# A change to a kernel

A Trainium2 kernel in Tile for eight cores. Each change is traced through the code before it is run; then its result is given, and at the end why.

## The inputs

From the reference program:

~~~python
kernel_name = 'mk_adj_ffn_d1_adj_r2_e09bed'
~~~

The reference program's inputs, by name, type and shape, before any split over the cores:

~~~text
x: bfloat16 [128, 128, 256]
adj: bfloat16 [128, 128]
L0_gnn_Wq: bfloat16 [256, 256]
L0_gnn_bq: bfloat16 [256]
L0_gnn_Wk: bfloat16 [256, 256]
L0_gnn_bk: bfloat16 [256]
L0_gnn_Wv: bfloat16 [256, 256]
L0_gnn_bv: bfloat16 [256]
L0_gnn_Wo: bfloat16 [256, 256]
L0_gnn_bo: bfloat16 [256]
L0_ffn_Wg: bfloat16 [256, 8]
L0_ffn_bg: bfloat16 [8]
L0_ffn_W1: bfloat16 [8, 256, 384]
L0_ffn_b1: bfloat16 [8, 384]
L0_ffn_W2: bfloat16 [8, 384, 256]
L0_ffn_b2: bfloat16 [8, 256]
~~~

## The kernel

This version passes the check below.

~~~python
import numpy as np
import concourse.bass as bass
from concourse import mybir
BF = mybir.dt.bfloat16
HF = mybir.dt.float16
F32 = mybir.dt.float32
I32 = mybir.dt.int32
U32 = mybir.dt.uint32
ALU = mybir.AluOpType
AF = mybir.ActivationFunctionType
AX = mybir.AxisListType
NB, D, NE, HID = 16, 256, 8, 384
SCALE = float(1.0 / np.sqrt(32.0))
DEN_SCALE = 2.0 ** -14
NSEG = 2
TPS = NB // NSEG
CAP = TPS * 128
BS = 256
NBLK = (2 * CAP - NE) // BS + NE
CAPS = CAP + BS
ROWS = NE * CAPS + BS
def input_shard_spec():
    return {"x": (("core_a", "core_b", "hbm"), None, None)}
def kernel(tc, ins, outs):
    import contextlib
    nc = tc.nc
    out = outs[0]
    g = lambda n: ins["L0_" + n]
    with contextlib.ExitStack() as st:
        st.enter_context(nc.allow_low_precision(reason="integer-valued indices and counts"))
        cst = st.enter_context(tc.sbuf_pool(name="cst", bufs=1))
        wk = st.enter_context(tc.sbuf_pool(name="wk", bufs=2))
        fk = st.enter_context(tc.sbuf_pool(name="fk", bufs=3))
        ast = st.enter_context(contextlib.ExitStack())
        pa = ast.enter_context(tc.psum_pool(name="pa", bufs=1))
        psc = pa.tile([128, 4, 2, 2, 128], F32, name="psc")
        pq = [pa.tile([128, 512], F32, name=f"pq{i}") for i in range(2)]
        pxp = pa.tile([128, 2, D], F32, name="pxp")
        ptp = pa.tile([128, 2, 512], HF, name="ptp")
        prr = pq[1][:, 256:512]
        x_sb = cst.tile([128, NB, D], BF, name="x_sb")
        wq = cst.tile([128, 2, D], BF, name="wq")
        wkk = cst.tile([128, 2, D], BF, name="wkk")
        wv = cst.tile([128, 2, D], BF, name="wv")
        wo = cst.tile([128, 2, D], BF, name="wo")
        wg = cst.tile([128, 2, NE], BF, name="wg")
        w1 = cst.tile([128, NE * 2 * HID], BF, name="w1")
        w2 = cst.tile([128, NE * 3 * D], BF, name="w2")
        adj = cst.tile([128, 128], BF, name="adj")
        brow = cst.tile([8, 128], BF, name="brow")
        b1r = cst.tile([NE, HID], BF, name="b1r")
        bo_row = cst.tile([1, D], BF, name="bo_row")
        bg_row = cst.tile([128, NE], BF, name="bg_row")
        xr = ins["x"].rearrange("b t d -> t b d")
        nc.sync.dma_start(out=x_sb[:, 0:2, :], in_=xr[:, 0:2, :])
        nc.scalar.dma_start(out=wq[:], in_=g("gnn_Wq").rearrange("(c p) n -> p c n", p=128))
        nc.sync.dma_start(out=x_sb[:, 2:4, :], in_=xr[:, 2:4, :])
        nc.scalar.dma_start(out=wkk[:], in_=g("gnn_Wk").rearrange("(c p) n -> p c n", p=128))
        nc.sync.dma_start(out=brow[0:2, :], in_=g("gnn_bq").rearrange("(c p) -> c p", p=128))
        nc.sync.dma_start(out=brow[2:4, :], in_=g("gnn_bk").rearrange("(c p) -> c p", p=128))
        nc.sync.dma_start(out=brow[4:6, :], in_=g("gnn_bv").rearrange("(c p) -> c p", p=128))
        nc.scalar.dma_start(out=adj[:], in_=ins["adj"][:, :])
        nc.scalar.dma_start(out=wv[:], in_=g("gnn_Wv").rearrange("(c p) n -> p c n", p=128))
        nc.scalar.dma_start(out=wo[:], in_=g("gnn_Wo").rearrange("(c p) n -> p c n", p=128))
        nc.sync.dma_start(out=bo_row[:], in_=g("gnn_bo").rearrange("(o n) -> o n", o=1))
        nc.sync.dma_start(out=wg[:], in_=g("ffn_Wg").rearrange("(c p) n -> p c n", p=128))
        nc.gpsimd.dma_start(out=bg_row[:], in_=g("ffn_bg").rearrange("(o n) -> o n", o=1).to_broadcast([128, NE]))
        nc.sync.dma_start(out=x_sb[:, 4:8, :], in_=xr[:, 4:8, :])
        nc.sync.dma_start(out=b1r[:], in_=g("ffn_b1")[:, :])
        for k in range(2, 4):
            nc.sync.dma_start(out=x_sb[:, 4 * k:4 * k + 4, :], in_=xr[:, 4 * k:4 * k + 4, :])
        b2all = cst.tile([128, NE * D], BF, name="b2all")
        zt = cst.tile([128, 2 * D], HF, name="zt")
        nc.vector.memset(zt[:].bitcast(F32), 0.0)
        zin = zt[:].rearrange("p (a d) -> p a d", a=2)
        xg = [nc.dram_tensor(f"xg{s}", (ROWS, D), HF) for s in range(NSEG)]
        yg = [nc.dram_tensor(f"yg{s}", (NBLK * BS, D), HF) for s in range(NSEG)]
        def late_loads(dep):
            nc.gpsimd.tensor_copy(w1[:, 0:1], dep)
            nc.gpsimd.tensor_copy(w2[:, 0:1], dep)
            nc.gpsimd.tensor_copy(b2all[:, 0:1], dep)
            for s in range(NSEG):
                nc.sync.dma_start(out=xg[s][NE * CAPS:ROWS, :].rearrange("(p a) d -> p a d", a=2), in_=zin)
            nc.sync.dma_start(out=w1[:].rearrange("p (e c n) -> p e c n", e=NE, c=2), in_=g("ffn_W1").rearrange("e (c p) n -> p e c n", p=128))
            nc.sync.dma_start(out=w2[:].rearrange("p (e c n) -> p e c n", e=NE, c=3), in_=g("ffn_W2").rearrange("e (c p) n -> p e c n", p=128))
            nc.sync.dma_start(out=b2all[:], in_=g("ffn_b2").rearrange("(o e) n -> o (e n)", o=1).to_broadcast([128, NE * D]))
        idh = cst.tile([128, 128], HF, name="idh")
        idb = cst.tile([128, 128], BF, name="idb")
        nc.gpsimd.memset(idb[:], 1.0)
        nc.gpsimd.affine_select(out=idb[:], in_=idb[:], pattern=[[-1, 128]], compare_op=ALU.is_equal,
                                fill=0.0, base=0, channel_multiplier=1)
        nc.vector.tensor_copy(idh[:], idb[:])
        mhalf = cst.tile([128, 4], F32, name="mhalf")
        nc.gpsimd.memset(mhalf[:], -0.5)
        row1 = cst.tile([128, 128], HF, name="row1")
        nc.gpsimd.memset(row1[:], 0.0)
        nc.gpsimd.memset(row1[0:1, :], 1.0)
        bo_f = cst.tile([128, D], HF, name="bo_f")
        nc.gpsimd.memset(bo_f[:], 0.0)
        mb = cst.tile([128, 128], BF, name="mb")
        big = 1e9 / SCALE
        nc.vector.tensor_scalar(out=mb[:], in0=adj[:], scalar1=big, scalar2=-big, op0=ALU.mult, op1=ALU.add)
        ones_h = cst.tile([128, 128], HF, name="ones_h")
        nc.gpsimd.memset(ones_h[:], 1.0)
        tri = cst.tile([128, 128], HF, name="tri")
        nc.gpsimd.affine_select(out=tri[:], in_=ones_h[:], pattern=[[1, 128]], compare_op=ALU.is_gt,
                                fill=0.0, base=0, channel_multiplier=-1)
        iota_e = cst.tile([128, NE], F32, name="iota_e")
        iota_i = cst.tile([128, 64], I32, name="iota_i")
        nc.gpsimd.iota(iota_i[:, 0:NE], pattern=[[1, NE]], base=0, channel_multiplier=0)
        nc.vector.tensor_copy(iota_e[:], iota_i[:, 0:NE])
        iota_b = cst.tile([128, NBLK], F32, name="iota_b")
        nc.gpsimd.iota(iota_i[:, 8:8 + NBLK], pattern=[[1, NBLK]], base=0, channel_multiplier=0)
        nc.vector.tensor_copy(iota_b[:], iota_i[:, 8:8 + NBLK])
        iota_p = cst.tile([128, 1], F32, name="iota_p")
        nc.gpsimd.iota(iota_i[:, 40:41], pattern=[[1, 1]], base=0, channel_multiplier=1)
        nc.vector.tensor_copy(iota_p[:], iota_i[:, 40:41])
        ebase = cst.tile([128, NE], F32, name="ebase")
        nc.vector.tensor_scalar(out=ebase[:], in0=iota_e[:], scalar1=float(CAPS), scalar2=None, op0=ALU.mult)
        b256 = cst.tile([128, NBLK], F32, name="b256")
        nc.vector.tensor_scalar(out=b256[:], in0=iota_b[:], scalar1=float(BS), scalar2=None, op0=ALU.mult)
        i256 = cst.tile([128, CAP // BS], F32, name="i256")
        nc.vector.tensor_scalar(out=i256[:], in0=iota_b[:, 0:CAP // BS], scalar1=float(BS), scalar2=None, op0=ALU.mult)
        le8 = cst.tile([128, NE, NE], F32, name="le8")
        nc.vector.tensor_tensor(out=le8[:], in0=iota_e[:].unsqueeze(1).to_broadcast([128, NE, NE]),
                                in1=iota_e[:].unsqueeze(2).to_broadcast([128, NE, NE]), op=ALU.is_le)
        bT = cst.tile([128, 8], F32, name="bT")
        tb = ptp[:, 0, :].bitcast(BF)
        nc.tensor.transpose(tb[:, 0:6], brow[0:6, :], idb[0:6, 0:6])
        nc.vector.tensor_copy(bT[:, 0:6], tb[:, 0:6])
        bvT = cst.tile([128, 2], BF, name="bvT")
        nc.vector.tensor_copy(bvT[:], tb[:, 4:6])
        pb = pq[0]
        for c in range(2):
            nc.tensor.matmul(pb[0:1, 0:D], bvT[:, c:c + 1], wo[:, c, :], start=(c == 0), stop=(c == 1))
        nc.vector.tensor_tensor(out=bo_f[0:1, :], in0=pb[0:1, 0:D], in1=bo_row[:], op=ALU.add)
        x1 = cst.tile([128, NB, D], F32, name="x1")
        oh = cst.tile([128, NB, 2, NE], HF, name="oh")
        posi = cst.tile([128, NB, 2], I32, name="posi")
        gidx = cst.tile([128, NB, 2], I32, name="gidx")
        gt = cst.tile([128, NB, 2], F32, name="gt")
        mxs = cst.tile([128, NB, 8], F32, name="mxs")
        xn = cst.tile([128, NB, D], HF, name="xn")
        v = cst.tile([128, 8, 8, 33], HF, name="v")
        nc.gpsimd.memset(v[:, :, :, 32:33], DEN_SCALE)
        def rstd(mv, n, nm):
            rs = wk.tile([128, n], F32, name="rs" + nm)
            ve = wk.tile([128, n], F32, name="ve" + nm)
            nc.vector.tensor_scalar(out=ve[:], in0=mv[:, :, 1], scalar1=1e-5, scalar2=None, op0=ALU.add)
            nc.gpsimd.tensor_tensor(out=rs[:], in0=ve[:], in1=mhalf[:, 0:n], op=ALU.pow)
            return rs
        def ln1(q):
            stt = wk.tile([128, 4, 6], F32, name="stta")
            mv = wk.tile([128, 4, 2], F32, name="mva")
            for j in range(4):
                nc.vector.bn_stats(out=stt[:, j, :], in_=x_sb[:, 4 * q + j, :])
                nc.vector.bn_aggr(out=mv[:, j, :], in_=stt[:, j, :])
            rs = rstd(mv, 4, "a")
            for j in range(4):
                nc.vector.tensor_scalar(out=xn[:, 4 * q + j, :], in0=x_sb[:, 4 * q + j, :], scalar1=mv[:, j, 0:1],
                                        scalar2=rs[:, j:j + 1], op0=ALU.subtract, op1=ALU.mult)
        tpc = [0]
        def tpslot():
            tpc[0] ^= 1
            return ptp[:, tpc[0], :]
        qkv = {}
        pqc = [0]
        def qkv_group(q):
            xnT = wk.tile([128, 2, 512], HF, name="xnT")
            qT = wk.tile([128, 2, 512], HF, name="qT")
            kT = wk.tile([128, 2, 512], HF, name="kT")
            qkv[q] = (qT, kT)
            def tr():
                for c in range(2):
                    tp = tpslot()
                    for j in range(4):
                        nc.tensor.transpose(tp[:, 128 * j:128 * j + 128], xn[:, 4 * q + j, 128 * c:128 * c + 128], idh[:])
                    nc.vector.tensor_copy(xnT[:, c, :], tp)
            def proj_qk(w, dst, b0):
                for c in range(2):
                    for k in range(2):
                        nc.tensor.matmul(pq[0][:], w[:, k, 128 * c:128 * c + 128], xnT[:, k, :], start=(k == 0), stop=(k == 1))
                    nc.scalar.activation(dst[:, c, :], pq[0][:], AF.Identity, bias=bT[:, b0 + c:b0 + c + 1])
            def proj_v():
                for j in range(4):
                    po = pq[1][:, 0:256]
                    for k in range(2):
                        nc.tensor.matmul(po, xnT[:, k, 128 * j:128 * j + 128], wv[:, k, :],
                                         start=(k == 0), stop=(k == 1), skip_group_check=True)
                    nc.scalar.copy(v[:, 4 * (q % 2) + j, :, 0:32], po.rearrange("p (h d) -> p h d", h=8))
            return [tr, lambda: proj_qk(wq, qT, 0), lambda: proj_qk(wkk, kT, 2), proj_v]
        Es = {}
        def scores(n):
            qT, kT = qkv[n // 4]
            t0, hb = 128 * (n % 4), n % 2
            for r in range(4):
                nc.tensor.matmul(psc[:, r, hb], mb[:], idb[:].unsqueeze(1).to_broadcast([128, 2, 128]),
                                 start=True, stop=False, skip_group_check=True)
            for c in range(2):
                for r in range(4):
                    nc.tensor.matmul(psc[:, r, hb, c, :], kT[32 * r:32 * r + 32, c, t0:t0 + 128],
                                     qT[32 * r:32 * r + 32, c, t0:t0 + 128], start=False,
                                     stop=(c == 1), skip_group_check=True)
            E_ = wk.tile([128, 4, 2, 128], BF, name="E_", bufs=3)
            nc.scalar.activation(E_[:], psc[:, :, hb], AF.Exp, scale=SCALE)
            Es[n] = E_
        ans = {}
        def attnv(n):
            E_ = Es.pop(n)
            hb = n % 2
            nm = psc[:, :, hb].rearrange("p r c n -> p r (c n)")[:, :, 0:66].rearrange("p r (c d) -> p r c d", c=2)
            for c in range(2):
                for r in range(4):
                    nc.tensor.matmul(nm[:, r, c, :], E_[:, r, c, :], v[:, n % 8, 4 * c + r, :], start=True, stop=True, skip_group_check=True)
            rec = wk.tile([128, 4, 2], F32, name="rec")
            nc.vector.reciprocal(rec[:], nm[:, :, :, 32])
            an = wk.tile([128, 2, 4, 32], HF, name="an", bufs=3)
            nc.vector.tensor_scalar(out=rec[:], in0=rec[:], scalar1=DEN_SCALE, scalar2=None, op0=ALU.mult)
            nc.vector.tensor_tensor(out=an[:].rearrange("p c r d -> p r c d"), in0=nm[:, :, :, 0:32],
                                    in1=rec[:].unsqueeze(3).to_broadcast([128, 4, 2, 32]), op=ALU.mult)
            ans[n] = an
        xn2s = {}
        def proj(n):
            an = ans.pop(n)
            tp = tpslot()[:, 0:256].rearrange("p (c n) -> p c n", c=2)
            for c in range(2):
                nc.tensor.transpose(tp[:, c, :], an[:, c].rearrange("p h d -> p (h d)"), idh[:])
            aT = wk.tile([128, 2, 128], HF, name="aT")
            nc.vector.tensor_copy(aT[:], tp)
            xp = pxp[:, n % 2, :]
            nc.tensor.matmul(xp, idb[:], x_sb[:, n, :], start=True, stop=False, skip_group_check=True)
            nc.tensor.matmul(xp, row1[:], bo_f[:], start=False, stop=False, skip_group_check=True)
            for c in range(2):
                nc.tensor.matmul(xp, aT[:, c, :], wo[:, c, :], start=False, stop=(c == 1), skip_group_check=True)
            nc.scalar.copy(x1[:, n, :], xp)
            if n % 2 == 0:
                xn2s["mv"] = wk.tile([128, 2, 2], F32, name="mvb")
            mv = xn2s["mv"]
            stt = wk.tile([128, 6], F32, name="sttb")
            nc.vector.bn_stats(out=stt[:], in_=xp)
            nc.vector.bn_aggr(out=mv[:, n % 2, :], in_=stt[:])
            if n % 2 == 1:
                rs = rstd(mv, 2, "b")
                xn2 = wk.tile([128, 2, D], HF, name="xn2", bufs=4)
                for j in range(2):
                    nc.vector.tensor_scalar(out=xn2[:, j, :], in0=x1[:, n - 1 + j, :], scalar1=mv[:, j, 0:1],
                                            scalar2=rs[:, j:j + 1], op0=ALU.subtract, op1=ALU.mult)
                xn2s[n // 2] = xn2
        acc_prev = [None]
        def route(u):
            t = 2 * u
            seg = t // TPS
            xn2 = xn2s.pop(u)
            tp = tpslot().rearrange("p (c j n) -> p c j n", c=2, j=2)
            for c in range(2):
                for j in range(2):
                    nc.tensor.transpose(tp[:, c, j, :], xn2[:, j, 128 * c:128 * c + 128], idh[:])
            xn2T = wk.tile([128, 2, 256], HF, name="xn2T")
            nc.vector.tensor_copy(xn2T[:], tp.rearrange("p c j n -> p c (j n)"))
            rp = prr[:, 0:16].rearrange("p (j e) -> p j e", j=2)
            for j in range(2):
                for c in range(2):
                    nc.tensor.matmul(rp[:, j, :], xn2T[:, c, 128 * j:128 * j + 128], wg[:, c, :],
                                     start=(c == 0), stop=(c == 1), skip_group_check=True)
            s = wk.tile([128, 2, NE], F32, name="s")
            nc.vector.tensor_tensor(out=s[:], in0=rp, in1=bg_row[:].unsqueeze(1).to_broadcast([128, 2, NE]), op=ALU.add)
            ix = wk.tile([128, 2, 8], U32, name="ix")
            for j in range(2):
                nc.vector.max(out=mxs[:, t + j, :], in_=s[:, j, :])
                nc.vector.max_index(out=ix[:, j, :], in_max=mxs[:, t + j, :], in_values=s[:, j, :])
            ixf = wk.tile([128, 2, 2], F32, name="ixf")
            nc.vector.tensor_copy(ixf[:], ix[:, :, 0:2])
            nc.vector.tensor_tensor(out=oh[:, t:t + 2], in0=iota_e[:].unsqueeze(1).unsqueeze(1).to_broadcast([128, 2, 2, NE]),
                                    in1=ixf[:].unsqueeze(3).to_broadcast([128, 2, 2, NE]), op=ALU.is_equal)
            A = wk.tile([128, 2, NE], HF, name="A")
            nc.vector.tensor_tensor(out=A[:], in0=oh[:, t:t + 2, 0, :], in1=oh[:, t:t + 2, 1, :], op=ALU.add)
            rk = prr[:, 16:32].rearrange("p (j e) -> p j e", j=2)
            first = t % TPS == 0
            for j in range(2):
                nc.tensor.matmul(rk[:, j, :], tri[:], A[:, j, :], start=True, stop=(first and j == 0), skip_group_check=True)
                if not first:
                    nc.tensor.matmul(rk[:, j, :], ones_h[:], acc_prev[0][:], start=False, stop=(j == 0), skip_group_check=True)
                if j == 1:
                    nc.tensor.matmul(rk[:, j, :], ones_h[:], A[:, 0, :], start=False, stop=True, skip_group_check=True)
            acc = wk.tile([128, NE], HF, name="acc", bufs=3)
            nc.gpsimd.tensor_tensor(out=acc[:], in0=A[:, 0, :], in1=A[:, 1, :], op=ALU.add)
            if not first:
                nc.gpsimd.tensor_tensor(out=acc[:], in0=acc[:], in1=acc_prev[0][:], op=ALU.add)
            acc_prev[0] = acc
            rkb = wk.tile([128, 2, NE], F32, name="rkb")
            nc.vector.tensor_tensor(out=rkb[:], in0=rk, in1=ebase[:].unsqueeze(1).to_broadcast([128, 2, NE]), op=ALU.add)
            tmp = wk.tile([128, 2, 2, NE], F32, name="tmp")
            nc.vector.tensor_tensor(out=tmp[:], in0=oh[:, t:t + 2], in1=rkb[:].unsqueeze(2).to_broadcast([128, 2, 2, NE]), op=ALU.mult)
            nc.vector.tensor_reduce(out=posi[:, t:t + 2, :], in_=tmp[:], axis=AX.X, op=ALU.add)
            for j in range(2):
                for k in range(2):
                    inst = nc.gpsimd.indirect_dma_start(
                        out=xg[seg][:, :], out_offset=bass.IndirectOffsetOnAxis(ap=posi[:, t + j, k:k + 1], axis=0),
                        in_=xn2[:, j, :], in_offset=None)
                    tc.declare_no_dep(inst.ins, group=f"sc{seg}", reason="scatters write distinct rows")
                    tc.add_to_no_dep_group(f"sc{seg}", inst.ins)
        def gates(seg):
            a, b = seg * TPS, (seg + 1) * TPS
            d12 = wk.tile([128, TPS], F32, name="d12")
            nc.vector.tensor_tensor(out=d12[:], in0=mxs[:, a:b, 1], in1=mxs[:, a:b, 0], op=ALU.subtract)
            ge = wk.tile([128, TPS], F32, name="ge")
            nc.scalar.activation(ge[:], d12[:], AF.Exp)
            gp = wk.tile([128, TPS], F32, name="gp")
            nc.vector.tensor_scalar(out=gp[:], in0=ge[:], scalar1=1.0, scalar2=None, op0=ALU.add)
            nc.vector.reciprocal(gt[:, a:b, 0], gp[:])
            nc.vector.tensor_tensor(out=gt[:, a:b, 1], in0=gt[:, a:b, 0], in1=ge[:], op=ALU.mult)
        def table(seg):
            cp = prr[:, 32:40]
            nc.tensor.matmul(cp, ones_h[:], acc_prev[0][:], start=True, stop=True, skip_group_check=True)
            pofs = wk.tile([1, NE], I32, name="pofs")
            nc.vector.tensor_tensor(out=pofs[:], in0=cp[0:1], in1=ebase[0:1], op=ALU.add)
            _, pads = nc.values_load_multi_w_load_instructions(pofs[0:1, :], engines=[mybir.EngineType.SP], min_val=0, max_val=NE * CAPS)
            for e in range(NE):
                inst = nc.sync.dma_start(out=xg[seg][bass.ds(pads[e], BS), :].rearrange("(p a) d -> p a d", a=2), in_=zin)
                tc.declare_no_dep(inst.ins, group=f"sc{seg}", reason="pad rows lie past the scattered rows")
                tc.add_to_no_dep_group(f"sc{seg}", inst.ins)
            n256 = CAP // BS
            gtm = wk.tile([128, NE, n256], F32, name="gtm")
            nc.vector.tensor_tensor(out=gtm[:], in0=cp.unsqueeze(2).to_broadcast([128, NE, n256]),
                                    in1=i256[:].unsqueeze(1).to_broadcast([128, NE, n256]), op=ALU.is_gt)
            nbk = wk.tile([128, NE], F32, name="nbk")
            nc.vector.tensor_reduce(out=nbk[:], in_=gtm[:], axis=AX.X, op=ALU.add)
            lm = wk.tile([128, NE, NE], F32, name="lm")
            nc.vector.tensor_tensor(out=lm[:], in0=le8[:], in1=nbk[:].unsqueeze(1).to_broadcast([128, NE, NE]), op=ALU.mult)
            ends = wk.tile([128, NE], F32, name="ends")
            nc.vector.tensor_reduce(out=ends[:], in_=lm[:], axis=AX.X, op=ALU.add)
            geb = wk.tile([128, NBLK, NE], F32, name="geb")
            nc.vector.tensor_tensor(out=geb[:], in0=iota_b[:].unsqueeze(2).to_broadcast([128, NBLK, NE]),
                                    in1=ends[:].unsqueeze(1).to_broadcast([128, NBLK, NE]), op=ALU.is_ge)
            ebk = wk.tile([128, NBLK], F32, name="ebk")
            nc.vector.tensor_reduce(out=ebk[:], in_=geb[:], axis=AX.X, op=ALU.add)
            voff = wk.tile([128, NE], F32, name="voff")
            nc.vector.tensor_scalar(out=voff[:], in0=nbk[:], scalar1=-float(BS), scalar2=float(CAPS), op0=ALU.mult, op1=ALU.add)
            nc.vector.tensor_tensor(out=geb[:], in0=geb[:], in1=voff[:].unsqueeze(1).to_broadcast([128, NBLK, NE]), op=ALU.mult)
            off = wk.tile([128, NBLK], F32, name="off")
            nc.vector.tensor_reduce(out=off[:], in_=geb[:], axis=AX.X, op=ALU.add)
            nc.vector.tensor_tensor(out=off[:], in0=off[:], in1=b256[:], op=ALU.add)
            tbl = wk.tile([1, 3, NBLK], I32, name="tbl")
            nc.vector.tensor_scalar(out=tbl[:, 0, :], in0=off[0:1, :], scalar1=float(NE * CAPS), scalar2=None, op0=ALU.min)
            nc.vector.tensor_scalar(out=tbl[:, 1, :], in0=ebk[0:1, :], scalar1=float(NE - 1), scalar2=768.0, op0=ALU.min, op1=ALU.mult)
            nc.vector.tensor_scalar(out=tbl[:, 2, :], in0=ebk[0:1, :], scalar1=float(NE - 1), scalar2=float(D), op0=ALU.min, op1=ALU.mult)
            ohb = wk.tile([NE, NBLK], BF, name="ohb")
            nc.vector.tensor_scalar(out=ohb[:], in0=ebk[0:NE, :], scalar1=iota_p[0:NE, :], scalar2=None, op0=ALU.is_equal)
            bps = prr[:, 48:48 + 3 * NBLK].rearrange("p (c b) -> p c b", c=3)
            for c in range(3):
                nc.tensor.matmul(bps[:, c, :], b1r[:, 128 * c:128 * c + 128], ohb[:], start=True, stop=True, skip_group_check=True)
            bias = wk.tile([128, 3, NBLK], F32, name="bias")
            nc.vector.tensor_copy(bias[:], bps)
            dl = wk.tile([128, NE], F32, name="dl")
            nc.vector.tensor_tensor(out=dl[:], in0=ends[:], in1=nbk[:], op=ALU.subtract)
            nc.vector.scalar_tensor_tensor(out=dl[:], in0=dl[:], scalar=float(BS), in1=ebase[:], op0=ALU.mult, op1=ALU.subtract)
            a, b = seg * TPS, (seg + 1) * TPS
            dm = wk.tile([128, TPS, 2, NE], F32, name="dm")
            nc.vector.tensor_tensor(out=dm[:], in0=oh[:, a:b], in1=dl[:].unsqueeze(1).unsqueeze(1).to_broadcast([128, TPS, 2, NE]), op=ALU.mult)
            dr = wk.tile([128, TPS, 2], F32, name="dr")
            nc.vector.tensor_reduce(out=dr[:], in_=dm[:], axis=AX.X, op=ALU.add)
            nc.vector.tensor_tensor(out=gidx[:, a:b, :], in0=dr[:], in1=posi[:, a:b, :], op=ALU.add)
            _, offs = nc.values_load_multi_w_load_instructions(tbl[0:1, 0, :], engines=[mybir.EngineType.SP], min_val=0, max_val=NE * CAPS)
            _, wofs = nc.values_load_multi_w_load_instructions(tbl[0:1, 1, :], engines=[mybir.EngineType.PE], min_val=0, max_val=(NE - 1) * 768)
            _, eids = nc.values_load_multi_w_load_instructions(tbl[0:1, 2, :], engines=[mybir.EngineType.DVE], min_val=0, max_val=(NE - 1) * D)
            return offs, wofs, eids, bias
        def block(seg, b, offs, wofs, eids, bias):
            xb = fk.tile([128, 2, D], HF, name="xb", bufs=5)
            nc.sync.dma_start(out=xb[:], in_=xg[seg][bass.ds(offs[b], BS), :].rearrange("(j p) d -> p j d", p=128))
            tp = pf.tile([128, 2, 2, 128], HF, name="tpb")
            for c in range(2):
                for j in range(2):
                    nc.tensor.transpose(tp[:, c, j, :], xb[:, j, 128 * c:128 * c + 128], idh[:])
            xT = fk.tile([128, 2, 256], HF, name="xT")
            nc.vector.tensor_copy(xT[:], tp[:].rearrange("p c j n -> p c (j n)"))
            hT = fk.tile([128, 3, 256], HF, name="hT")
            ps = pf.tile([128, 4, 256], F32, name="ps1")
            for c in range(3):
                for k in range(2):
                    nc.tensor.matmul(ps[:, c, :], w1[:, bass.ds(wofs[b] + (k * HID + 128 * c), 128)], xT[:, k, :],
                                     start=(k == 0), stop=(k == 1))
                nc.scalar.activation(hT[:, c, :], ps[:, c, :], AF.Gelu, bias=bias[:, c, b:b + 1])
            yp = pf.tile([128, 2, D], F32, name="yp")
            for j in range(2):
                for c in range(3):
                    nc.tensor.matmul(yp[:, j, :], hT[:, c, 128 * j:128 * j + 128], w2[:, bass.ds(wofs[b] + c * D, D)],
                                     start=(c == 0), stop=(c == 2))
            yb = fk.tile([128, 2, D], HF, name="yb")
            nc.vector.tensor_tensor(out=yb[:], in0=yp[:], in1=b2all[:, bass.ds(eids[b], D)].unsqueeze(1).to_broadcast([128, 2, D]), op=ALU.add)
            nc.sync.dma_start(out=yg[seg][BS * b:BS * b + BS, :].rearrange("(j p) d -> p j d", p=128), in_=yb[:])
        def combine(q):
            seg = 4 * q // TPS
            ob = fk.tile([128, 4, D], BF, name="ob", bufs=4)
            for j in range(4):
                t = 4 * q + j
                ys = []
                for k in range(2):
                    y = fk.tile([128, D], HF, name=f"y{k}")
                    nc.gpsimd.indirect_dma_start(out=y[:], out_offset=None, in_=yg[seg][:, :],
                                                 in_offset=bass.IndirectOffsetOnAxis(ap=gidx[:, t, k:k + 1], axis=0))
                    ys.append(y)
                nc.vector.scalar_tensor_tensor(out=x1[:, t, :], in0=ys[0][:], scalar=gt[:, t, 0:1], in1=x1[:, t, :],
                                               op0=ALU.mult, op1=ALU.add)
                nc.vector.scalar_tensor_tensor(out=ob[:, j, :], in0=ys[1][:], scalar=gt[:, t, 1:2], in1=x1[:, t, :],
                                               op0=ALU.mult, op1=ALU.add)
            dst = cst.tile([128, 8, 4, D], BF, name=f"ev{q}")
            with tc.collective(replica_groups=[list(range(8))], shared_outs=[dst[:]], sems=1) as cc:
                (recv,) = cc.sems
                cc.remote_dma_broadcast_einops(dst[:], ob[:], remote_sem=recv, repeat="R p j f -> S p R j f")
                cc.wait_inc(recv, 16, acquire=[dst[:]])
            for r in range(8):
                eng = nc.sync if r % 2 == 0 else nc.scalar
                eng.dma_start(out=out[16 * r + 4 * q:16 * r + 4 * q + 4].rearrange("b t d -> t b d"), in_=dst[:, r])
        ln1(0)
        late = []
        for f in qkv_group(0):
            f()
        late_loads(qkv[0][0][:, 0, 0:1])
        for q in range(1, 4):
            ln1(q)
        scores(0)
        tabs = []
        pend = []
        for n in range(NB):
            if n % 4 == 0 and n < 12:
                pend = qkv_group(n // 4 + 1)
            if n >= 1:
                proj(n - 1)
            attnv(n)
            if n < NB - 1:
                if (n + 1) % 4 == 0:
                    while pend:
                        pend.pop(0)()
                scores(n + 1)
            if n % 2 == 0 and n >= 2:
                route(n // 2 - 1)
                if n % TPS == 0:
                    gates(n // TPS - 1)
                    tabs.append(table(n // TPS - 1))
            if pend:
                pend.pop(0)()
        proj(NB - 1)
        route(NB // 2 - 1)
        gates(NSEG - 1)
        tabs.append(table(NSEG - 1))
        ast.close()
        pf = st.enter_context(tc.psum_pool(name="pf", bufs=2, reuse_waits="tile"))
        for b in range(NBLK):
            block(0, b, *tabs[0])
        for q in range(2):
            combine(q)
        for b in range(NBLK):
            block(1, b, *tabs[1])
        for q in range(2, 4):
            combine(q)
~~~

## The check

Each version is built for the chip and then run in the instruction-level simulator with its race detector on. The run must end, and the outputs must be finite and agree with the reference within bounds. A version can fail by a data race, a semaphore race, a deadlock, NaN or inf, wrong values, a read of memory that it has not written, or a refusal by the build. The simulator fills memory that was never written with NaN and refuses most reads of bytes that still belong to an earlier tile. Tile gives a tile its slot at its first write; tiles of one tag take their slots in the order in which the code first writes them, while other ready work may be reordered; a deadlock over slots is found when the kernel is built.

## Change 1, to the kernel above

~~~diff
--- before.py
+++ after.py
@@ -36,7 +36,9 @@
         psc = pa.tile([128, 4, 2, 2, 128], F32, name="psc")
         pq = [pa.tile([128, 512], F32, name=f"pq{i}") for i in range(2)]
         pxp = pa.tile([128, 2, D], F32, name="pxp")
-        ptp = pa.tile([128, 2, 512], HF, name="ptp")
+        ptt = pa.tile([128, 2, 512], HF, name="ptt")
+        ptp = ptt[:, 0, :]
+        pta = ptt[:, 1, :].rearrange("p (a n) -> p a n", a=2)
         prr = pq[1][:, 256:512]
         x_sb = cst.tile([128, NB, D], BF, name="x_sb")
         wq = cst.tile([128, 2, D], BF, name="wq")
@@ -125,7 +127,7 @@
         nc.vector.tensor_tensor(out=le8[:], in0=iota_e[:].unsqueeze(1).to_broadcast([128, NE, NE]),
                                 in1=iota_e[:].unsqueeze(2).to_broadcast([128, NE, NE]), op=ALU.is_le)
         bT = cst.tile([128, 8], F32, name="bT")
-        tb = ptp[:, 0, :].bitcast(BF)
+        tb = ptp.bitcast(BF)
         nc.tensor.transpose(tb[:, 0:6], brow[0:6, :], idb[0:6, 0:6])
         nc.vector.tensor_copy(bT[:, 0:6], tb[:, 0:6])
         bvT = cst.tile([128, 2], BF, name="bvT")
@@ -149,46 +151,43 @@
             nc.vector.tensor_scalar(out=ve[:], in0=mv[:, :, 1], scalar1=1e-5, scalar2=None, op0=ALU.add)
             nc.gpsimd.tensor_tensor(out=rs[:], in0=ve[:], in1=mhalf[:, 0:n], op=ALU.pow)
             return rs
-        def ln1(q):
-            stt = wk.tile([128, 4, 6], F32, name="stta")
-            mv = wk.tile([128, 4, 2], F32, name="mva")
+        mv1, rs1 = {}, {}
+        def ln1_stats(n):
+            q, j = n // 4, n % 4
+            if j == 0:
+                mv1[q] = wk.tile([128, 4, 2], F32, name="mva", bufs=3)
+            stt = wk.tile([128, 6], F32, name="stta")
+            nc.vector.bn_stats(out=stt[:], in_=x_sb[:, n, :])
+            nc.vector.bn_aggr(out=mv1[q][:, j, :], in_=stt[:])
+            if j == 3:
+                rs1[q] = rstd(mv1[q], 4, "a")
+        def ln1_apply(q):
             for j in range(4):
-                nc.vector.bn_stats(out=stt[:, j, :], in_=x_sb[:, 4 * q + j, :])
-                nc.vector.bn_aggr(out=mv[:, j, :], in_=stt[:, j, :])
-            rs = rstd(mv, 4, "a")
-            for j in range(4):
-                nc.vector.tensor_scalar(out=xn[:, 4 * q + j, :], in0=x_sb[:, 4 * q + j, :], scalar1=mv[:, j, 0:1],
-                                        scalar2=rs[:, j:j + 1], op0=ALU.subtract, op1=ALU.mult)
-        tpc = [0]
-        def tpslot():
-            tpc[0] ^= 1
-            return ptp[:, tpc[0], :]
+                nc.vector.tensor_scalar(out=xn[:, 4 * q + j, :], in0=x_sb[:, 4 * q + j, :], scalar1=mv1[q][:, j, 0:1],
+                                        scalar2=rs1[q][:, j:j + 1], op0=ALU.subtract, op1=ALU.mult)
         qkv = {}
-        pqc = [0]
         def qkv_group(q):
             xnT = wk.tile([128, 2, 512], HF, name="xnT")
             qT = wk.tile([128, 2, 512], HF, name="qT")
             kT = wk.tile([128, 2, 512], HF, name="kT")
             qkv[q] = (qT, kT)
-            def tr():
-                for c in range(2):
-                    tp = tpslot()
-                    for j in range(4):
-                        nc.tensor.transpose(tp[:, 128 * j:128 * j + 128], xn[:, 4 * q + j, 128 * c:128 * c + 128], idh[:])
-                    nc.vector.tensor_copy(xnT[:, c, :], tp)
-            def proj_qk(w, dst, b0):
-                for c in range(2):
+            def tr(c):
+                for j in range(4):
+                    nc.tensor.transpose(ptp[:, 128 * j:128 * j + 128], xn[:, 4 * q + j, 128 * c:128 * c + 128], idh[:])
+                nc.vector.tensor_copy(xnT[:, c, :], ptp)
+            def proj_qk(w, dst, b0, c):
+                for k in range(2):
+                    nc.tensor.matmul(pq[0][:], w[:, k, 128 * c:128 * c + 128], xnT[:, k, :], start=(k == 0), stop=(k == 1))
+                nc.scalar.activation(dst[:, c, :], pq[0][:], AF.Identity, bias=bT[:, b0 + c:b0 + c + 1])
+            def proj_v(jj):
+                for j in range(2):
                     for k in range(2):
-                        nc.tensor.matmul(pq[0][:], w[:, k, 128 * c:128 * c + 128], xnT[:, k, :], start=(k == 0), stop=(k == 1))
-                    nc.scalar.activation(dst[:, c, :], pq[0][:], AF.Identity, bias=bT[:, b0 + c:b0 + c + 1])
-            def proj_v():
-                for j in range(4):
-                    po = pq[1][:, 0:256]
-                    for k in range(2):
-                        nc.tensor.matmul(po, xnT[:, k, 128 * j:128 * j + 128], wv[:, k, :],
-                                         start=(k == 0), stop=(k == 1), skip_group_check=True)
-                    nc.scalar.copy(v[:, 4 * (q % 2) + j, :, 0:32], po.rearrange("p (h d) -> p h d", h=8))
-            return [tr, lambda: proj_qk(wq, qT, 0), lambda: proj_qk(wkk, kT, 2), proj_v]
+                        nc.tensor.matmul(pq[0][:, D * j:D * j + D], xnT[:, k, 128 * (2 * jj + j):128 * (2 * jj + j) + 128], wv[:, k, :],
+                                         start=(k == 0), stop=(k == 1))
+                vs = 4 * (q % 2) + 2 * jj
+                nc.scalar.copy(v[:, vs:vs + 2, :, 0:32], pq[0][:].rearrange("p (j h d) -> p j h d", j=2, h=8))
+            return [lambda: tr(0), lambda: tr(1), lambda: proj_qk(wq, qT, 0, 0), lambda: proj_qk(wq, qT, 0, 1),
+                    lambda: proj_qk(wkk, kT, 2, 0), lambda: proj_qk(wkk, kT, 2, 1), lambda: proj_v(0), lambda: proj_v(1)]
         Es = {}
         def scores(n):
             qT, kT = qkv[n // 4]
@@ -219,54 +218,68 @@
             nc.vector.tensor_tensor(out=an[:].rearrange("p c r d -> p r c d"), in0=nm[:, :, :, 0:32],
                                     in1=rec[:].unsqueeze(3).to_broadcast([128, 4, 2, 32]), op=ALU.mult)
             ans[n] = an
-        xn2s = {}
-        def proj(n):
+        mv2s, xn2s, rss, aTs = {}, {}, {}, {}
+        def proj_t(n):
             an = ans.pop(n)
-            tp = tpslot()[:, 0:256].rearrange("p (c n) -> p c n", c=2)
+            tp = pta[:, n % 2, :].rearrange("p (c n) -> p c n", c=2)
             for c in range(2):
                 nc.tensor.transpose(tp[:, c, :], an[:, c].rearrange("p h d -> p (h d)"), idh[:])
             aT = wk.tile([128, 2, 128], HF, name="aT")
             nc.vector.tensor_copy(aT[:], tp)
+            aTs[n] = aT
             xp = pxp[:, n % 2, :]
             nc.tensor.matmul(xp, idb[:], x_sb[:, n, :], start=True, stop=False, skip_group_check=True)
             nc.tensor.matmul(xp, row1[:], bo_f[:], start=False, stop=False, skip_group_check=True)
+        def proj_o(n):
+            aT = aTs.pop(n)
+            xp = pxp[:, n % 2, :]
             for c in range(2):
                 nc.tensor.matmul(xp, aT[:, c, :], wo[:, c, :], start=False, stop=(c == 1), skip_group_check=True)
             nc.scalar.copy(x1[:, n, :], xp)
+        def ln2_stats(n):
+            xp = pxp[:, n % 2, :]
             if n % 2 == 0:
-                xn2s["mv"] = wk.tile([128, 2, 2], F32, name="mvb")
-            mv = xn2s["mv"]
+                mv2s[n // 2] = wk.tile([128, 2, 2], F32, name="mvb")
+            mv = mv2s[n // 2]
             stt = wk.tile([128, 6], F32, name="sttb")
             nc.vector.bn_stats(out=stt[:], in_=xp)
             nc.vector.bn_aggr(out=mv[:, n % 2, :], in_=stt[:])
             if n % 2 == 1:
-                rs = rstd(mv, 2, "b")
-                xn2 = wk.tile([128, 2, D], HF, name="xn2", bufs=4)
-                for j in range(2):
-                    nc.vector.tensor_scalar(out=xn2[:, j, :], in0=x1[:, n - 1 + j, :], scalar1=mv[:, j, 0:1],
-                                            scalar2=rs[:, j:j + 1], op0=ALU.subtract, op1=ALU.mult)
-                xn2s[n // 2] = xn2
-        acc_prev = [None]
-        def route(u):
-            t = 2 * u
-            seg = t // TPS
-            xn2 = xn2s.pop(u)
-            tp = tpslot().rearrange("p (c j n) -> p c j n", c=2, j=2)
+                rss[n // 2] = rstd(mv, 2, "b")
+        def ln2_apply(u):
+            mv, rs = mv2s.pop(u), rss.pop(u)
+            xn2 = wk.tile([128, 2, D], HF, name="xn2", bufs=4)
+            for j in range(2):
+                nc.vector.tensor_scalar(out=xn2[:, j, :], in0=x1[:, 2 * u + j, :], scalar1=mv[:, j, 0:1],
+                                        scalar2=rs[:, j:j + 1], op0=ALU.subtract, op1=ALU.mult)
+            xn2s[u] = xn2
+        def route_t(u):
+            xn2 = xn2s[u]
+            tp = ptp.rearrange("p (c j n) -> p c j n", c=2, j=2)
             for c in range(2):
                 for j in range(2):
                     nc.tensor.transpose(tp[:, c, j, :], xn2[:, j, 128 * c:128 * c + 128], idh[:])
             xn2T = wk.tile([128, 2, 256], HF, name="xn2T")
             nc.vector.tensor_copy(xn2T[:], tp.rearrange("p c j n -> p c (j n)"))
+            xn2s[u, "T"] = xn2T
+        def route_r(u):
+            xn2T = xn2s.pop((u, "T"))
             rp = prr[:, 0:16].rearrange("p (j e) -> p j e", j=2)
             for j in range(2):
                 for c in range(2):
                     nc.tensor.matmul(rp[:, j, :], xn2T[:, c, 128 * j:128 * j + 128], wg[:, c, :],
                                      start=(c == 0), stop=(c == 1), skip_group_check=True)
+        acc_prev = [None]
+        As = {}
+        def route_top(u):
+            t = 2 * u
+            rp = prr[:, 0:16].rearrange("p (j e) -> p j e", j=2)
             s = wk.tile([128, 2, NE], F32, name="s")
             nc.vector.tensor_tensor(out=s[:], in0=rp, in1=bg_row[:].unsqueeze(1).to_broadcast([128, 2, NE]), op=ALU.add)
             ix = wk.tile([128, 2, 8], U32, name="ix")
             for j in range(2):
                 nc.vector.max(out=mxs[:, t + j, :], in_=s[:, j, :])
+            for j in range(2):
                 nc.vector.max_index(out=ix[:, j, :], in_max=mxs[:, t + j, :], in_values=s[:, j, :])
             ixf = wk.tile([128, 2, 2], F32, name="ixf")
             nc.vector.tensor_copy(ixf[:], ix[:, :, 0:2])
@@ -274,6 +287,10 @@
                                     in1=ixf[:].unsqueeze(3).to_broadcast([128, 2, 2, NE]), op=ALU.is_equal)
             A = wk.tile([128, 2, NE], HF, name="A")
             nc.vector.tensor_tensor(out=A[:], in0=oh[:, t:t + 2, 0, :], in1=oh[:, t:t + 2, 1, :], op=ALU.add)
+            As[u] = A
+        def route_rank(u):
+            t = 2 * u
+            A = As.pop(u)
             rk = prr[:, 16:32].rearrange("p (j e) -> p j e", j=2)
             first = t % TPS == 0
             for j in range(2):
@@ -287,18 +304,23 @@
             if not first:
                 nc.gpsimd.tensor_tensor(out=acc[:], in0=acc[:], in1=acc_prev[0][:], op=ALU.add)
             acc_prev[0] = acc
+        def route_pos(u):
+            t = 2 * u
+            rk = prr[:, 16:32].rearrange("p (j e) -> p j e", j=2)
             rkb = wk.tile([128, 2, NE], F32, name="rkb")
             nc.vector.tensor_tensor(out=rkb[:], in0=rk, in1=ebase[:].unsqueeze(1).to_broadcast([128, 2, NE]), op=ALU.add)
             tmp = wk.tile([128, 2, 2, NE], F32, name="tmp")
             nc.vector.tensor_tensor(out=tmp[:], in0=oh[:, t:t + 2], in1=rkb[:].unsqueeze(2).to_broadcast([128, 2, 2, NE]), op=ALU.mult)
             nc.vector.tensor_reduce(out=posi[:, t:t + 2, :], in_=tmp[:], axis=AX.X, op=ALU.add)
-            for j in range(2):
-                for k in range(2):
-                    inst = nc.gpsimd.indirect_dma_start(
-                        out=xg[seg][:, :], out_offset=bass.IndirectOffsetOnAxis(ap=posi[:, t + j, k:k + 1], axis=0),
-                        in_=xn2[:, j, :], in_offset=None)
-                    tc.declare_no_dep(inst.ins, group=f"sc{seg}", reason="scatters write distinct rows")
-                    tc.add_to_no_dep_group(f"sc{seg}", inst.ins)
+        def scatter(u, j):
+            t = 2 * u
+            seg = t // TPS
+            for k in range(2):
+                inst = nc.gpsimd.indirect_dma_start(
+                    out=xg[seg][:, :], out_offset=bass.IndirectOffsetOnAxis(ap=posi[:, t + j, k:k + 1], axis=0),
+                    in_=xn2s[u][:, j, :], in_offset=None)
+                tc.declare_no_dep(inst.ins, group=f"sc{seg}", reason="scatters write distinct rows")
+                tc.add_to_no_dep_group(f"sc{seg}", inst.ins)
         def gates(seg):
             a, b = seg * TPS, (seg + 1) * TPS
             d12 = wk.tile([128, TPS], F32, name="d12")
@@ -361,6 +383,8 @@
             nc.vector.tensor_reduce(out=dr[:], in_=dm[:], axis=AX.X, op=ALU.add)
             nc.vector.tensor_tensor(out=gidx[:, a:b, :], in0=dr[:], in1=posi[:, a:b, :], op=ALU.add)
             _, offs = nc.values_load_multi_w_load_instructions(tbl[0:1, 0, :], engines=[mybir.EngineType.SP], min_val=0, max_val=NE * CAPS)
+            return offs, tbl, bias
+        def table_regs(offs, tbl, bias):
             _, wofs = nc.values_load_multi_w_load_instructions(tbl[0:1, 1, :], engines=[mybir.EngineType.PE], min_val=0, max_val=(NE - 1) * 768)
             _, eids = nc.values_load_multi_w_load_instructions(tbl[0:1, 2, :], engines=[mybir.EngineType.DVE], min_val=0, max_val=(NE - 1) * D)
             return offs, wofs, eids, bias
@@ -411,41 +435,70 @@
             for r in range(8):
                 eng = nc.sync if r % 2 == 0 else nc.scalar
                 eng.dma_start(out=out[16 * r + 4 * q:16 * r + 4 * q + 4].rearrange("b t d -> t b d"), in_=dst[:, r])
-        ln1(0)
-        late = []
-        for f in qkv_group(0):
+        for n in range(4):
+            ln1_stats(n)
+        ln1_apply(0)
+        ms = st.enter_context(contextlib.ExitStack())
+        ms.enter_context(tc.manual_schedule(engines={mybir.EngineType.PE, mybir.EngineType.Activation, mybir.EngineType.DVE, mybir.EngineType.Pool}))
+        for i, f in enumerate(qkv_group(0)):
             f()
-        late_loads(qkv[0][0][:, 0, 0:1])
-        for q in range(1, 4):
-            ln1(q)
+            if i == 2:
+                late_loads(qkv[0][0][:, 0, 0:1])
+            if 2 <= i < 6:
+                ln1_stats(i + 2)
         scores(0)
+        ln1_apply(1)
         tabs = []
         pend = []
-        for n in range(NB):
-            if n % 4 == 0 and n < 12:
+        LAST = NB + 5
+        for n in range(LAST):
+            if n % 4 == 0 and n // 4 + 1 < 4:
+                if n // 4 + 1 >= 2:
+                    ln1_apply(n // 4 + 1)
                 pend = qkv_group(n // 4 + 1)
-            if n >= 1:
-                proj(n - 1)
-            attnv(n)
-            if n < NB - 1:
-                if (n + 1) % 4 == 0:
-                    while pend:
-                        pend.pop(0)()
-                scores(n + 1)
-            if n % 2 == 0 and n >= 2:
-                route(n // 2 - 1)
-                if n % TPS == 0:
-                    gates(n // TPS - 1)
-                    tabs.append(table(n // TPS - 1))
+            odd = n % 2 == 1
+            if n < NB:
+                attnv(n)
+            m = n - 1
+            if m < NB and m >= 0:
+                proj_t(m)
+            u = (n - 3) // 2
+            if odd and 0 <= u < NB // 2:
+                ln2_apply(u)
             if pend:
                 pend.pop(0)()
-        proj(NB - 1)
-        route(NB // 2 - 1)
-        gates(NSEG - 1)
-        tabs.append(table(NSEG - 1))
+            if m < NB and m >= 0:
+                proj_o(m)
+            if odd and 0 <= u < NB // 2:
+                route_t(u)
+            u2 = (n - 4) // 2
+            if not odd and 0 <= u2 < NB // 2:
+                route_top(u2)
+            if m < NB and m >= 0:
+                ln2_stats(m)
+            if n + 1 < NB:
+                scores(n + 1)
+            if n + 8 < NB:
+                ln1_stats(n + 8)
+            if pend:
+                pend.pop(0)()
+            if odd and 0 <= u < NB // 2:
+                route_r(u)
+            if not odd and 0 <= u2 < NB // 2:
+                route_rank(u2)
+                route_pos(u2)
+                scatter(u2, 0)
+                scatter(u2, 1)
+                if (2 * u2 + 2) % TPS == 0:
+                    gates(u2 // (TPS // 2))
+                    tabs.append(table(u2 // (TPS // 2)))
+        ms.close()
         ast.close()
         pf = st.enter_context(tc.psum_pool(name="pf", bufs=2, reuse_waits="tile"))
+        tabs[0] = table_regs(*tabs[0])
         for b in range(NBLK):
+            if b == 6:
+                tabs[1] = table_regs(*tabs[1])
             block(0, b, *tabs[0])
         for q in range(2):
             combine(q)
~~~

### Trace

1. Hunks, in order.
- PSUM: `ptt` `[128, 2, 512]` HF replaces `ptp`. `ptp` is now its half 0 and `pta` its half 1, split in two.
- `tb = ptp.bitcast(BF)`.
- `ln1` becomes `ln1_stats(n)`/`ln1_apply(q)`. Tags `mva` (now 3 bufs) and `stta` (now `[128, 6]`).
- `qkv_group` returns eight closures, and V moves from `pq[1]` to both halves of `pq[0]`.
- `proj` becomes `proj_t`, `proj_o`, `ln2_stats`, `ln2_apply`. `route` becomes `route_t/_r/_top/_rank/_pos` and `scatter`.
- `table` returns `offs, tbl, bias`; `table_regs` loads PE and DVE registers later.
- The driver is a skewed pipeline to `LAST = 21` under `manual_schedule` for PE, ACT, DVE and Pool.

2. PSUM space. `psc` is 4·2·2·128·4 = 8192 B per partition, 4 banks. `pq` is 2 banks, `pxp` 2·256·4 = 2048 B, `ptt` 2·512·2 = 2048 B. The sum is 8 banks, as before.

3. Shapes of the views. `ptp` is `[128, 512]`; `route_t` splits it 2·2·128 = 512. `pta[:, n % 2, :]` is 256 wide, split 2·128. `tb[:, 0:6]` sits at the start of half 0. All transposes are 128 (or 6) contiguous halfwords from an even start, so the paired 2-byte writes land at their own addresses.

4. Does a transpose in the `ptt` bank hurt anything accumulating? The Trainium skill's PSUM page says such a transpose clears the bank's bits. No matmul accumulates in `ptt`, so there is nothing to lose. PE against DVE on the two halves is one tensor in one bank, which Tile serializes.

5. Split accumulation in `pxp`. `proj_t(m)` issues `idb` with `start=True`, then `row1`; `proj_o(m)` adds two `wo` products. On PE between them: one `pend` closure, which writes `ptp` or `pq[0]`. Other `pxp` starts: only `proj_t(m+1)`, one trip later. With m=4 (n=5): start on half 0, closure, `proj_o(4)`, then n=6 starts half 1. Half 1's start ahead of `proj_o(4)` would clear half 0's open bits, since the zero region is the whole bank; PE is listed in `manual_schedule(engines={...PE...})`, so the traced order stands.

6. V in `pq[0]`. j=0: `start` at k=0, `stop` at k=1; j=1 then starts on columns 256:512. That clears bits only; j=0's finished data stays. The ACT copy takes `[128, 2, 8, 32]` to `v[:, vs:vs+2, :, 0:32]`, equal counts. Group 0 fills slots 0..3, group 1 fills 4..7.

7. Is each operand ready for `scores`? Group 1 pops: n=0 tr0, tr1; n=1 q0, q1; n=2 k0, k1; n=3 v0, then `scores(4)`, then v1. `scores(4)` needs q and k only, both done at n=2. `attnv(4)` runs at n=4, after v1. Eight closures are used up by n=3, so `pend = qkv_group(2)` at n=4 drops nothing. Group 2 writes `v` slots 0..3 at n=7, after `attnv(0..3)`; group 3 writes 4..7 at n=11, after `attnv(7)`.

8. LN1 coverage. Tiles 0..3 come before the section, 4..7 from `ln1_stats(i + 2)` for i=2..5, 8..15 from `ln1_stats(n + 8)` for n=0..7. Applies: 0 at the start, 1 after `scores(0)`, 2 at n=4 (tile 11 done at n=3), 3 at n=8 (tile 15 done at n=7). Every `mv1` and `rs1` precedes its reader.

9. Could a fixed order deadlock over slots? Each tag's slot must be freed by accesses earlier in the trace.
- `mva`, 3: the fourth comes at n=4, and group 0 was applied before the loop.
- `rsa`, 2: the third comes at n=3; the first is done.
- `qT`/`kT`, 2: group 2 writes from n=5 on, while group 0's last reader `scores(3)` is at n=2. Group 3 writes at n=9; group 1's last is `scores(7)` at n=6.
- `xnT`: group 2 at n=4, group 0 finished before the loop.
- `mvb`, 2: pair u is born at n=2u+1 and last read at n=2u+3, ahead of `ln2_stats` there. `rsb` lives one trip.
- `xn2`, 4: born n=2u+3, scattered n=2u+4.
- `an`, `E_`, `aT`, `A`, `acc`: at most two live within 2 or 3.

Nothing waits on a later release.

10. Routing, first, middle and last. u=0: stats of tile 1 at n=2; `ln2_apply`, `route_t`, `route_r` at n=3; top, rank, pos, scatter at n=4. u=3: n=9 and n=10, where `(2*3+2) % 8 == 0` gives `gates(0)`, `table(0)`. u=7: n=17 and n=18, giving `gates(1)`, `table(1)`. `rp` written at n=2u+3 is read at 2u+4, before `route_r(u+1)` at 2u+5. u=4 is `first`, so `acc_prev` restarts. n=19 and n=20 do nothing.

11. `prr` in bank `pq[1]`: columns 0:16, 16:32, 32:40, and 48:93 for NBLK=15. In-order PE means no open group there sees another start; `rk` j=0 ends before j=1 starts.

12. `late_loads` at i=2 reads `qT[:, 0, 0:1]`. Closure 2 is `proj_qk(wq, qT, 0, 0)`, whose ACT writes `dst[:, 0, :]`. Written in time.

13. Scatters and pads. Both scatters of every pair in a segment are traced before its `table`, so block reads follow the whole group. Pad rows begin at `cp + ebase`, beyond scattered rows, with CAPS = CAP + 256 leaving room. The no-dep claim still holds.

14. Delayed registers. `tbl` has two tiles on two slots, so `table(1)` does not overwrite `table(0)`'s. `tabs[0]` becomes a four-tuple before block 0; `tabs[1]` becomes one at b=6, before `block(1, ...)`. `wk` stays open. `offs` is still loaded inside `table`.

15. Closing. `ms.close()` precedes `ast.close()`; `pf` needs 2 + 4 + 2 = 8 banks and waits for the `pa` tiles. SP is outside the manual engines, and its waits point to earlier trace entries. How `manual_schedule` works inside is not among the printed lines.

16. Forecast: no fault found. The riskiest new access is the open `pxp` group across `proj_t`/`proj_o`, closed by the PE entry in `manual_schedule` and by the closures writing only `ptp` and `pq[0]`. Left over is the builder's handling of the manual section. A pass is expected.

Verdict before the run: it passes the check (chance of passing: 85 in 100).

### Result

The version passed the check.

## Why change 1 passed

A near version read memory that it had not written, or went out of bounds:

~~~text
concourse.bass_interp.WorkerFailure: Worker process crashed during simulation: 1 (exit code 1), 2 (exit code 1), 3 (exit code 1), 4 (exit code 1), 5 (exit code 1), 6 (exit code 1), 7 (exit code 1), 8 (exit code 1)
Worker 1 raised RuntimeError: Attempt to read data for sbuf tensor qT_221 (id: 55) accessed memory that's uninitialized
(The other workers' errors are in this exception's `raised`, and on stderr.)
~~~

From that version to this one:

~~~diff
--- before.py
+++ after.py
@@ -443,5 +443,5 @@
         for i, f in enumerate(qkv_group(0)):
             f()
-            if i == 1:
+            if i == 2:
                 late_loads(qkv[0][0][:, 0, 0:1])
             if 2 <= i < 6:
~~~

The place most easily broken is the early call `late_loads(qkv[0][0][:, 0, 0:1])`. Its argument is group 0's `qT`, chunk 0, column 0, and its first use is `nc.gpsimd.tensor_copy(w1[:, 0:1], dep)`.

The change splits four closures into eight, ordered tr(0), tr(1), then `proj_qk(wq, qT, 0, 0)`. Only that third closure writes `qT[:, 0, :]`, through the ACT activation into `dst[:, c, :]`. Each closure runs as `f()` before the test on `i`, so `if i == 2:` traces the copy after the writer, and Tile orders Pool behind ACT by the dependency.

The near version had `if i == 1:`. Of the group's closures only the two `tr` calls, which fill `xnT`, had then been traced, so no earlier write to `qT` existed for the copy to depend on. Its message, `Attempt to read data for sbuf tensor qT_221` ... `uninitialized`, names that tensor; the reader is likely the first copy into `w1`, since the message prints no instruction. The one differing line is the whole cause.

The kernel before the change called `late_loads` after the whole loop over `qkv_group(0)`, which protected the read there.

The deciding rule comes from the code and the message: a dependency follows traced order, and a read traced before any write meets memory that was never written, which the simulator refuses here as uninitialized.

The trace in hindsight. The forecast was right. Step 12 decided it: closure 2 is `proj_qk(wq, qT, 0, 0)` and writes the bytes that `late_loads` reads. The recount of slots, trips, tiles and banks agrees, including NBLK = 15, columns 48:93 and the eight `pf` banks. Step 16 ranked the open `pxp` group as riskiest, while the near failure sat at step 12's read. Steps 5 and 15 leaned on unprinted workings of `manual_schedule`; the pass settles for this build and simulator that the section builds, meets no slot deadlock and gives right values. A chip run is not run.

To carry over. When a stage is split into more closures and a call is keyed to a closure index, recount which closure first writes the bytes that call reads, and check that it is traced earlier.
